# A change to a kernel

A Trainium2 kernel in raw Bass. Each change is traced through the code before it is run; then its result is given, and at the end why.

## The inputs

From the reference program:

~~~python
kernel_name = 'mk_gnn_preln_d4_gnn_r8_7f565c'
~~~

The reference program's inputs, by name, type and shape:

~~~text
x: float32 [6250, 64]
src: int32 [200000]
dst: int32 [200000]
edge_attr_32: float32 [200000, 32]
L0_gnn_Wq: float32 [64, 64]
L0_gnn_bq: float32 [64]
L0_gnn_Wk: float32 [64, 64]
L0_gnn_bk: float32 [64]
L0_gnn_Wv: float32 [64, 64]
L0_gnn_bv: float32 [64]
L0_gnn_Wo: float32 [64, 64]
L0_gnn_bo: float32 [64]
L0_gnn_Wf: float32 [64, 64]
L0_gnn_bf: float32 [64]
L0_gnn_gamma: float32 [64]
L0_gnn_beta: float32 [64]
L1_gnn_W: float32 [64, 64]
L1_gnn_b: float32 [64]
L2_gnn_W1: float32 [64, 160]
L2_gnn_b1: float32 [64]
L2_gnn_W2: float32 [64, 64]
L2_gnn_b2: float32 [64]
L2_gnn_w_ih: float32 [192, 64]
L2_gnn_w_hh: float32 [192, 64]
L2_gnn_b_ih: float32 [192]
L2_gnn_b_hh: float32 [192]
~~~

## The kernel

This version passes the check below. Parts that the changes do not touch are left out, as marked.

~~~python
from contextlib import ExitStack
import concourse.bass as bass
from concourse import mybir
ALU = mybir.AluOpType
ACT = mybir.ActivationFunctionType
AX = mybir.AxisListType
F32 = mybir.dt.float32
BF16 = mybir.dt.bfloat16
I32 = mybir.dt.int32
P = 128
NODES, EDGES, D, DE = 6250, 200000, 64, 32
HEADS, DH = 4, 16
TILES = -(-NODES // P)
NPAD = TILES * P
FULL = NODES // P
REST = NODES - FULL * P
CHUNKS = -(-EDGES // P)
EPAD = CHUNKS * P
U = 4
R = 4
STEPS = -(-(CHUNKS + TILES - 1) // (U * R)) * U * R
ROUNDS = STEPS // (U * R)
SB = -(-(STEPS + U * R) // P)
SPAD = SB * P
NTAB = 4 * -(-SB // 4)
N_WEIGHTS = 29
GT = 7
NR = TILES // GT
PARTS = ((0, 4), (4, NR))
PART_TILES = [slice(a * GT, b * GT) for a, b in PARTS]
LAG = TILES - 1
W0 = D + HEADS + 1
SCALE = float(D) ** -0.5
CLIP = 5.0 / SCALE
EPS = 1e-5
BIG = 1 << 16
OUTSIDE = 1000.0
TILE_BITS, CHUNK_BITS = 64, 2048
OROWS = 125
OLEN = EDGES // OROWS
assert OROWS * OLEN == EDGES and OLEN <= TILES * W0
assert TILES % GT == 0 and TILES <= TILE_BITS and CHUNKS <= CHUNK_BITS and REST > 0
def build_gnn(nc, x, src, dst, attr, wq, bq, wk, bk, wv, bv, wo, bo, wf, bf, gamma, beta,
              w_gcn, b_gcn, w1t, b1, w2t, b2, wiht, whht, bih, bhh, out):
    with ExitStack() as ctx:
        def sb(name, shape, dt=F32):
            return ctx.enter_context(nc.sbuf_tensor(name, shape, dt))
        def sem(name):
            return ctx.enter_context(nc.semaphore(name))
        def dram(name, shape, dt=F32):
            return nc.dram_tensor(name, shape, dt).ap()
# ... lines 52 to 61 left out
        acc = sb("acc", [P, U, TILES * W0])
        cnt = sb("cnt", [P, TILES])
# ... lines 64 to 73 left out
        gat = sb("gat", [P, R, U, 2 * D])
# ... lines 75 to 80 left out
        attT = sb("attT", [P, 2, P])
        olo = oht[:, :, :, :].rearrange("p a u n -> p (a u n)").bitcast(BF16).rearrange("p (k u n) -> p k u n", k=R, u=U)
        ohi = prod[:, :, :].rearrange("p a n -> p (a n)").bitcast(BF16)[:, 0:R * U * TILES].rearrange("p (k u n) -> p k u n", k=R, u=U)
        hb = gat[:, :, :, :].rearrange("p k u d -> p (k u d)")[:, 0:2 * GT * D].rearrange("p (m t d) -> p m t d", m=2, t=GT)
        hT = sb("hT", [D + 1, 2, GT * P])
        ident = sb("ident", [P, P])
        iota_i, iota = sb("iota_i", [P, P], I32), sb("iota", [P, P])
        step_i, step = sb("step_i", [P, SB], I32), sb("step", [P, SB])
        zeros = sb("zeros", [P, U * W0])
        zerob = sb("zerob", [P, P], BF16)
        ones = sb("ones", [1, P])
        padi = sb("padi", [1, 2, P], I32)
        w_kvqf = sb("w_kvqf", [D + 1, 4 * D])
        w_o, w_g = sb("w_o", [D + 1, D]), sb("w_g", [D + 1, D])
        w_pq, w_m = sb("w_pq", [D + 1, 2 * D]), sb("w_m", [D + 1, D])
        w_i, w_h = sb("w_i", [D + 1, 4 * D]), sb("w_h", [D + 1, 4 * D])
        w_e = sb("w_e", [P, U * D])
        brow, bc = sb("brow", [1, 4 * D]), sb("bc", [P, 4 * D])
        CW = CHUNKS
        flat = acc[:, :, :].rearrange("p u n -> p (u n)")
        WIN = LAG + P
# ... lines 102 to 117 left out
        fell = sb("fell", [P, 1])
# ... lines 119 to 123 left out
        keys, same, before, below = (acc[:, 3, n * P:(n + 1) * P] for n in range(2, 6))
# ... lines 125 to 128 left out
        ps = ctx.enter_context(nc.psum_tensor("ps", [P, 8, 512], F32))
# ... lines 130 to 135 left out
        s_x, s_w, s_copy, s_pad = sem("x_loaded"), sem("weights_loaded"), sem("edges_copied"), sem("edges_padded")
# ... lines 137 to 141 left out
        s_bc = sem("broadcast_done")
        s_bcc = sem("table_block_copied")
        s_bcs = sem("broadcast_rows_copied")
# ... lines 145 to 151 left out
        s_d = sem("vector_chain")
        s_var, s_sd = sem("variances_ready"), sem("deviations_ready")
        s_stage, s_table = sem("table_staged"), sem("table_stored")
        s_gates, s_gact = sem("gates_ready"), sem("gates_done")
        s_hist = sem("sources_counted")
        s_fin, s_out = sem("result_ready"), sem("result_stored")
        NPROD = 6
        PJ = [dict(ready=sem(f"proj{n}_input"), hb=sem(f"proj{n}_staged"), tr=sem(f"proj{n}_turned"),
                   ht=sem(f"proj{n}_turned_copied"), mm=sem(f"proj{n}_product"), ev=sem(f"proj{n}_taken"))
              for n in range(NPROD)]
# ... lines 162 to 164 left out
        L = [dict({key: sem(f"l{n}_{name}") for key, name in names.items()}, land=[sem(f"l{n}_landed{k}") for k in range(R)])
# ... lines 166 to 169 left out
        def proj_specs():
            flats = stage[:, :, :].rearrange("p a n -> p (a n)")
            kv = flats.rearrange("p (t c) -> p t c", c=2 * D)
            gates = flat[:, 0:TILES * 4 * D].rearrange("p (t c) -> p t c", c=4 * D)
            pst = stage[:, 0, :].rearrange("p (t c) -> p t c", c=D)
            one = lambda a, w, width: [(a, w, [(0, width, True, True)])]
            both = [(y, w_i, [(0, 3 * D, True, False)]), (h, w_h, [(0, 2 * D, False, True), (3 * D, 4 * D, False, True)])]
            return [
                (one(h, w_kvqf, 4 * D), 4 * D, [(0, 2 * D, kv), (2 * D, 3 * D, q), (3 * D, 4 * D, y)]),
                (one(h, w_o, D), D, [(0, D, pst)]),
                (one(h, w_g, D), D, [(0, D, y)]),
                (one(h, w_pq, 2 * D), 2 * D, [(0, D, pst), (D, 2 * D, q)]),
                (both, 4 * D, [(0, 4 * D, gates)]),
                (one(y, w_m, D), D, [(0, D, pst)]),
            ]
        SPEC = proj_specs()
        outp = ps[:, 2:6, :].rearrange("p b (j c) -> p (b j) c", c=4 * D)
        def wait_last(eng, semaphore, count):
            if not isinstance(count, int) or count > 0:
                eng.wait_ge(semaphore, count)
        def round_tiles(a, i):
            return a[:, bass.ds(i * GT, GT), :]
        def proj_pe(pe, n, part):
            s, srcs, width = PJ[n], SPEC[n][0], SPEC[n][1]
            M = len(srcs)
            with pe.Fori(*PARTS[part]) as i:
                for m in range(M):
                    staged, copied = pe.to_reg(i * M + m + 1), pe.to_reg(i * M + m)
                    pe.wait_ge(s_pool, 2)
                    pe.wait_ge(s["hb"], staged)
                    if m > 0:
                        pe.wait_ge(s["ht"], copied)
                    for t in range(GT):
                        mm = nc.tensor.transpose(ps[0:D, t // 4, (t % 4) * P:(t % 4 + 1) * P], hb[:, m, t, :], ident[:, :])
                    mm.then_inc(s["tr"], 1)
                pe.wait_ge(s["ht"], (i + 1) * M)
                for t in range(GT):
                    for m, (_, w, spans) in enumerate(srcs):
                        for a, b, start, stop in spans:
                            mm = nc.tensor.matmul(outp[:, t, a:b], hT[:, m, t * P:(t + 1) * P], w[:, a:b],
                                                  start=start, stop=stop, skip_group_check=M > 1)
                mm.then_inc(s["mm"], 1)
        def proj_act(act, n, part):
            s, srcs, _, dests = PJ[n], *SPEC[n]
            M = len(srcs)
            def stage_tiles(i):
                for m, (a, _, _) in enumerate(srcs):
                    nc.scalar.copy(hb[:, m, :, :], round_tiles(a, i)).then_inc(s["hb"], 1)
            def body(i, more):
                for m in range(M):
                    act.wait_ge(s["tr"], i * M + m + 1)
                    nc.scalar.copy(hT[0:D, m, 0:4 * P], ps[0:D, 0, :])
                    nc.scalar.copy(hT[0:D, m, 4 * P:GT * P], ps[0:D, 1, 0:(GT - 4) * P]).then_inc(s["ht"], 1)
                if more:
                    stage_tiles(i + 1)
                act.wait_ge(s["mm"], i + 1)
                for a, b, to in dests:
                    ins = nc.scalar.copy(round_tiles(to, i)[:, :, 0:b - a], outp[:, 0:GT, a:b])
                ins.then_inc(s["ev"], 1)
            first, end = PARTS[part]
            act.wait_ge(s["ready"], part + 1)
            stage_tiles(first)
            with act.Fori(first, end - 1) as i:
                body(i, True)
            body(end - 1, False)
        def edge_pool(pool, n, table, width, free):
            s = L[n]
            with pool.Fori(0, ROUNDS) as i:
                for k in range(R):
                    count = pool.to_reg(i * R + k + 1)
                    pool.wait_ge(s_table, 32 * (n + 1))
                    pool.wait_ge(s[free], count)
                    pool.wait_ge(s["idx"], count)
                    for u in range(U):
                        nc.gpsimd.indirect_dma_start(
                            gat[:, k, u, 0:width], None, table,
                            bass.IndirectOffsetOnAxis(ap=idx[:, k, u:u + 1], axis=0)).then_inc(s["land"][k], 16)
        def first_indices(act, n):
            act.wait_ge(s_bcc, NTAB // 4)
            for k in range(R):
                nc.scalar.copy(idx[:, k, :], sidx[:, k * U:(k + 1) * U]).then_inc(L[n]["idx"], 1)
        def next_indices(act, n, i, k):
            act.wait_ge(L[n]["land"][k], (i + 1) * 16 * U)
            act.wait_ge(s_bcc, NTAB)
            nc.scalar.copy(idx[:, k, :], sidx[:, bass.ds((i * R + k + R) * U, U)]).then_inc(L[n]["idx"], 1)
        def one_hot(dve, n, i, k, extra=False):
            kk = k % R
            at = (i * R + k) * U
# ... lines 258 to 268 left out
        def tile_of(eng, packed, u):
            return nc.s_assert_within(eng.snap((packed >> (6 * u)) & (TILE_BITS - 1)), 0, TILES - 1,
                                      skip_runtime_bounds_check_because="tiles are clamped where they are packed")
        def load_tiles(eng, g):
            packed = eng.value_load(tpk[0:1, bass.ds(g + 2, 1)])
            return [tile_of(eng, packed, u) for u in range(U)]
        def accumulate(dve, n, g, k, lag, places, width, us=range(U)):
            s, bank = L[n], (k + lag) % 2
            if us[0] == 0:
                dve.wait_ge(s["agg"], g + R + 1 - lag)
                dve.wait_ge(s["acc"], g + 1)
            for u in us:
                a = acc[:, u, bass.ds(places[u] * width, width)]
                ins = nc.vector.tensor_tensor(a, a, ps[:, 4 + bank, u * width:(u + 1) * width], ALU.add)
            if us[-1] == U - 1:
                ins.then_inc(s["acc"], 1)
        def zero_acc(dve, n, width, us=U):
            nc.vector.memset(acc[:, 0:us, 0:TILES * width], 0.0).then_inc(L[n]["acc"], 1)
        def zero_acc_act(act, us, width):
            return nc.scalar.copy(acc[:, us, 0:TILES * width], zeros[:, 0:1].unsqueeze(2).to_broadcast([P, us.stop - us.start, TILES * width]))
        def zero_sums(pe, n, lag, width):
            pe.wait_ge(L[n]["acc"], 1)
            nc.tensor.matmul(ps[:, 4 + lag % 2, 0:U * width], zeros[:, 0:P], zeros[:, 0:U * width],
                             start=True, stop=True).then_inc(L[n]["agg"], R + 1 - lag)
        def zero_group(dve, n):
            s = L[n]
            nc.vector.memset(oh[:, R - 1, :, :], 0.0)
            if n == 0:
                nc.vector.memset(gat[:, R - 1, :, :], 0.0)
            nc.vector.memset(msg[:, 1, :, 0:W0 - 1], 0.0).then_inc(s["exp"], 1)
            nc.vector.memset(small[:, 0, 0:1], 0.0).then_inc(s["used"], R - 1 if n == 0 else R)
        def sum_edges(pe, n, g, k, width, rhs):
            pe.wait_ge(L[n]["acc"], g + 1)
            for u in range(U):
                mm = nc.tensor.matmul(ps[:, 4 + k % 2, u * width:(u + 1) * width], oh[:, k, u, :], rhs(u),
                                      start=True, stop=True)
            return mm
        def sum_messages(pe, n, g, k1, width):
            s = L[n]
            if n == 0:
                pe.wait_ge(s["used"], g + R)
            else:
                pe.wait_ge(s["exp"], g + 1)
            sum_edges(pe, n, g, k1, width, lambda u: msg[:, k1 % 2, u, 0:width]).then_inc(s["agg"], 1)
        def turn_onehot(pe, n, at, kk, b):
            for u in range(U):
                mm = nc.tensor.transpose(ps[:, b, u * P:(u + 1) * P], oh[:, kk, u, :], ident[:, :])
            mm.then_inc(L[n]["t"], 1)
        def dst_rows(pe, n, i, k, first):
            b = k % 2
            places = load_tiles(pe, i * R + k)
            pe.wait_ge(L[n]["oht"], i * R + k + 1)
            if first is not None:
                first()
            qf = q[:, :, :].rearrange("p t d -> p (t d)")
            for u in range(U):
                mm = nc.tensor.matmul(ps[:, 2 + b, u * D:(u + 1) * D], oht[:, b, u, :],
                                      qf[:, bass.ds(places[u] * D, D)], start=first is None, stop=True,
                                      skip_group_check=True)
            mm.then_inc(L[n]["qe"], 1)
        col = lambda a: a.rearrange("(p o) -> p o", o=1)
        WHOLE = EDGES // P
        LEFT = EDGES - WHOLE * P
        def chunks_of(eng, body):
            body(0, P)
            with eng.Fori(1, WHOLE) as c:
                body(c, P)
            if LEFT:
                body(WHOLE, LEFT)
        def sort_sp(sp):
            def count(c, n):
                wait_last(sp, S1["put"], c * 16)
                sp.dma_start(key_i[0:n, :], col(dst[bass.ds(c * P, n)]), allow_slow_non_contiguous=True).then_inc(S1["load"], 16)
                sp.dma_start(keys_i[0:n, 0:n], dst[bass.ds(c * P, n)].rearrange("(o a) -> o a", o=1).to_broadcast([n, n])).then_inc(S1["load"], 16)
# ... lines 343 to 352 left out
            def place(c, n):
                for put in S2["put"]:
                    wait_last(sp, put, c * 16)
                sp.dma_start(key_i[0:n, :], col(dst[bass.ds(c * P, n)]), allow_slow_non_contiguous=True).then_inc(S2["load"], 16)
                sp.dma_start(src_i[0:n, :], col(src[bass.ds(c * P, n)]), allow_slow_non_contiguous=True).then_inc(S2["more"], 16)
                sp.dma_start(attr_c[0:n, :], attr[bass.ds(c * P, n), :]).then_inc(S2["more"], 16)
# ... lines 359 to 367 left out
            def after(semaphore, count):
                count = count if isinstance(count, int) else pool.to_reg(count)
                pool.wait_ge(s_pool, 5)
                pool.wait_ge(semaphore, count)
            def count(c, n):
                after(S1["load"], (c + 1) * 32)
                nc.gpsimd.indirect_dma_start(seen[0:n, :], None, row(counts), at(key_i[0:n, :])).then_inc(S1["seen"], 16)
                after(S1["new"], c + 1)
                nc.gpsimd.indirect_dma_start(row(counts), at(idx_i[0:n, :]), fresh[0:n, :], None).then_inc(S1["put"], 16)
            def place(c, n):
                after(S2["load"], (c + 1) * 16)
                nc.gpsimd.indirect_dma_start(seen[0:n, :], None, row(counts), at(key_i[0:n, :])).then_inc(S2["seen"], 16)
                after(S2["more"], (c + 1) * 32)
                pool.wait_ge(S2["pos"], c + 1)
                for put, to, of in zip(S2["put"], (row(dst_s), row(src_s), attr_s), (key_i, src_i, attr_c)):
                    nc.gpsimd.indirect_dma_start(to, at(pos_i[0:n, :]), of[0:n, :], None).then_inc(put, 16)
# ... lines 384 to 390 left out
        def sort_dve(dve):
            v = nc.vector
            LINKS = 8
            def count(c, n):
                done = [0]
                def link(ins):
                    done[0] += 1
                    ins.then_inc(S1["chain"], 1)
                    dve.wait_ge(S1["chain"], c * LINKS + done[0])
# ... lines 400 to 414 left out
            def place(c, n):
                dve.wait_ge(S2["seen"], (c + 1) * 16)
                v.tensor_tensor(pos_i[0:n, :], ranks[0:n, bass.ds(c, 1)], seen[0:n, :], ALU.add).then_inc(S2["pos"], 1)
            done = [0]
            def link(ins):
                done[0] += 1
                ins.then_inc(S1["scanned"], 1)
                dve.wait_ge(S1["scanned"], done[0])
# ... lines 423 to 425 left out
            chunks_of(dve, count)
            dve.wait_ge(S1["row"], 32)
            zrow = h[0:1, :, :].rearrange("p t d -> p (t d)")
            link(v.memset(zrow, 0.0))
# ... lines 430 to 439 left out
        def _(sp):
            sp.wait_ge(s_const, 1)
            sp.dma_start(crow_i[0:1, 0, :], dst.rearrange("(a o) -> o a", a=EDGES)[:, 0:EDGES:P], allow_slow_non_contiguous=True).then_inc(s_ends, 16)
            sp.dma_start(crow_i[0:1, 1, 0:CHUNKS - 1], dst.rearrange("(a o) -> o a", a=EDGES)[:, P - 1:EDGES:P], allow_slow_non_contiguous=True).then_inc(s_ends, 16)
            sp.dma_start(crow_i[0:1, 1, CHUNKS - 1:CHUNKS], dst[EDGES - 1:EDGES].rearrange("(o a) -> o a", o=1)).then_inc(s_ends, 16)
            sp.dma_start(order_i, dst.rearrange("(a b) -> a b", b=OLEN)).then_inc(s_order, 16)
            sp.dma_start(next_i[0:OROWS - 1, :], dst.rearrange("(a b) -> a b", b=OLEN)[1:OROWS, 0:1], allow_slow_non_contiguous=True).then_inc(s_order, 16)
            for t0, t1, r in ((0, FULL, P), (FULL, TILES, REST)):
                part = x[t0 * P:t0 * P + (t1 - t0 - 1) * P + r, :].rearrange("(t p) f -> p t f", p=r)
# ... lines 449 to 452 left out
            sp.dma_start(src_s[EDGES:EPAD].rearrange("(o a) -> o a", o=1), padi[0:1, 1, 0:EPAD - EDGES]).then_inc(s_pad, 16)
            wload = [(w_kvqf[0:D, 0:D], wk), (w_kvqf[0:D, D:2 * D], wv), (w_kvqf[0:D, 2 * D:3 * D], wq),
                     (w_kvqf[0:D, 3 * D:4 * D], wf), (w_o[0:D, :], wo), (w_g[0:D, :], w_gcn),
                     (w_pq[0:D, 0:D], w1t[0:D, :]), (w_pq[0:D, D:2 * D], w1t[D:2 * D, :]), (w_m[0:D, :], w2t),
                     (w_i[0:D, 0:3 * D], wiht), (w_h[0:D, 0:2 * D], whht[:, 0:2 * D]),
                     (w_h[0:D, 3 * D:4 * D], whht[:, 2 * D:3 * D])]
            row = lambda v: v.rearrange("(o a) -> o a", o=1)
            wload += [(w_kvqf[D:D + 1, 0:D], row(bk)), (w_kvqf[D:D + 1, D:2 * D], row(bv)),
                      (w_kvqf[D:D + 1, 2 * D:3 * D], row(bq)), (w_kvqf[D:D + 1, 3 * D:4 * D], row(bf)),
                      (w_o[D:D + 1, :], row(bo)), (w_pq[D:D + 1, 0:D], row(b1)), (w_i[D:D + 1, 0:3 * D], row(bih)),
                      (w_h[D:D + 1, 0:2 * D], row(bhh[0:2 * D])), (w_h[D:D + 1, 3 * D:4 * D], row(bhh[2 * D:3 * D]))]
            wload += [(brow[0:1, n * D:(n + 1) * D], row(v)) for n, v in enumerate((gamma, beta, b_gcn, b2))]
            wload += [(w_e[DE * u:DE * (u + 1), D * u:D * (u + 1)], w1t[2 * D:2 * D + DE, :]) for u in range(U)]
            for to, of in wload:
                sp.dma_start(to, of).then_inc(s_w, 16)
            assert len(wload) == N_WEIGHTS
            sp.dma_start(attr_s[0:EDGES, :].rearrange("(a b) f -> a (b f)", b=125), attr.rearrange("(a b) f -> a (b f)", b=125)).then_inc(s_acopy, 16)
            sp.dma_start(attr_s[EDGES:EPAD, :], zeros[0:EPAD - EDGES, 0:DE]).then_inc(s_acopy, 16)
            sp.wait_ge(s_flag, 1)
# ... lines 472 to 479 left out
            def store_rows(table, of, part):
                tiles = PART_TILES[part]
                sp.dma_start(table.rearrange("(t p) f -> p t f", p=P)[:, tiles, :], of[:, tiles, :]).then_inc(s_table, 16)
            staged = stage[:, 0, :].rearrange("p (t f) -> p t f", f=D)
            kv = stage[:, :, :].rearrange("p a n -> p (a n)").rearrange("p (t f) -> p t f", f=2 * D)
            for part, (_, end) in enumerate(PARTS):
                sp.wait_ge(PJ[0]["ev"], end)
                store_rows(kv_rows, kv, part)
            for part in range(2):
                sp.wait_ge(s_stage, part + 1)
                store_rows(rows[0], y, part)
            for part, (_, end) in enumerate(PARTS):
                sp.wait_ge(PJ[3]["ev"], end)
                store_rows(rows[1], staged, part)
            sp.wait_ge(s_packl, 32)
            sp.wait_ge(s_acopy, 32)
            def load_attributes(g, k):
                sp.wait_ge(s_atc, g + 1)
                for half in range(U // 2):
                    at = g * (U // 2) + half
                    packed = sp.value_load(cpk[0:1, at:at + 1] if isinstance(at, int) else cpk[0:1, bass.ds(at, 1)])
                    for e in range(2):
                        c = nc.s_assert_within(sp.snap((packed >> (11 * e)) & (CHUNK_BITS - 1)), 0, CHUNKS - 1,
                                               skip_runtime_bounds_check_because="a count of chunks less one")
                        sp.dma_start(att[:, k, 2 * half + e, :], attr_s[bass.ds(c * P, P), :]).then_inc(s_att[k], 16)
            with sp.Fori(0, ROUNDS) as i:
                for k in range(R):
# ... lines 507 to 519 left out
        def _(pool):
# ... lines 521 to 526 left out
            nc.gpsimd.iota(chunk_no, [[1, CW]], base=0, channel_multiplier=0,
                           allow_small_or_imprecise_dtypes=True).then_inc(s_pool, 1)
            pool.wait_ge(s_flag, 1)
            with pool.If(pool.value_load(unsorted[0:1, 0:1]) > 0):
# ... lines 531 to 534 left out
            for j in range(SB):
                for to, of, landed in ((dg, dst_s, s_eg), (sg, src_s, s_eg2)):
                    nc.gpsimd.indirect_dma_start(
                        to[:, j * P:(j + 1) * P], None, of.rearrange("(c e) -> c e", e=P),
                        bass.IndirectOffsetOnAxis(ap=cs_i[:, j:j + 1], axis=0)).then_inc(landed, 16)
            edge_pool(pool, 0, kv_rows, 2 * D, "used")
            edge_pool(pool, 1, rows[0], D, "agg")
# ... lines 542 to 544 left out
        def _(act):
            roots = iter(range(12))
            def root(part):
                act.wait_ge(s_var, next(roots) + 1)
                nc.scalar.activation(small[:, 3, PART_TILES[part]], small[:, 2, PART_TILES[part]], ACT.Sqrt).then_inc(s_sd, 1)
            def root_of_degrees(rows):
                act.wait_ge(s_var, next(roots) + 1)
                nc.scalar.activation(rd[:, rows, :], rd[:, rows, :], ACT.Sqrt).then_inc(s_sd, 1)
            root(0)
            for n, to in enumerate((off_p, w_p)):
                act.wait_ge(s_bc, n + 1)
                nc.scalar.copy(to[:, P:P + CW], ps[:, 4 * n:4 * n + 4, :].rearrange("p b n -> p (b n)")[:, 0:CW]).then_inc(s_bcs, 1)
            act.wait_ge(s_bc, 3)
            nc.scalar.copy(bc[:, :], ps[:, 7, 0:4 * D]).then_inc(s_bcs, 1)
            proj_act(act, 0, 0)
            root(1)
            proj_act(act, 0, 1)
            for t, to in enumerate((sidx, dloc, slo, shi)):
                for j in range(0, SB, 4):
                    m = min(4, SB - j)
                    n = t * (-(-SB // 4)) + j // 4
                    act.wait_ge(s_tabt, n + 1)
                    nc.scalar.copy(to[:, j * P:(j + m) * P], ps[:, n % 2, 0:m * P]).then_inc(s_bcc, 1)
                if t == 0:
                    first_indices(act, 0)
            zero_acc_act(act, slice(U // 2, U), W0).then_inc(s_half, 1)
            s = L[0]
            act.wait_ge(s["t"], 1)
            nc.scalar.copy(oht[:, 0, :, :], ps[:, 0, :]).then_inc(s["oht"], 1)
            with act.Fori(0, ROUNDS) as i:
                for k in range(R):
                    b = k % 2
                    act.wait_ge(s["t"], i * R + k + 2)
                    nc.scalar.copy(oht[:, 1 - b, :, :], ps[:, 1 - b, :]).then_inc(s["oht"], 1)
                    act.wait_ge(s["clip"], i * R + k + 1)
                    act.wait_ge(s["agg"], i * R + k + 3)
# ... lines 581 to 603 left out
            act.wait_ge(s["t"], 1)
            nc.scalar.copy(oht[:, 0, :, :], ps[:, 0, :]).then_inc(s["oht"], 1)
            act.wait_ge(s_atc, R + 1)
            nc.scalar.copy(attT[:, 0, :], ps[:, 6, 0:P]).then_inc(s["clip"], 1)
            with act.Fori(0, ROUNDS) as i:
                for k in range(R):
                    b = k % 2
                    act.wait_ge(s["t"], i * R + k + 2)
                    nc.scalar.copy(oht[:, 1 - b, :, :], ps[:, 1 - b, :]).then_inc(s["oht"], 1)
                    act.wait_ge(s_atc, i * R + k + 2 + R)
                    nc.scalar.copy(attT[:, 1 - b, :], ps[:, 7 - b, 0:P]).then_inc(s["clip"], 1)
                    act.wait_ge(s["used"], i * R + k + 5)
                    act.wait_ge(s["agg"], i * R + k + 3)
# ... lines 617 to 619 left out
            def sigmoids(part):
                act.wait_ge(PJ[4]["ev"], PARTS[part][1])
                a = gates[:, PART_TILES[part], 0:2 * D]
                nc.scalar.activation(a, a, ACT.Sigmoid).then_inc(s_gact, 1)
            def tanhs(part):
                act.wait_ge(s_gates, part + 1)
                a = gates[:, PART_TILES[part], 2 * D:3 * D]
                nc.scalar.activation(a, a, ACT.Tanh).then_inc(s_gact, 1)
            for part in range(2):
                proj_act(act, 5, part)
            proj_act(act, 4, 0)
            sigmoids(0)
            proj_act(act, 4, 1)
# ... lines 633 to 645 left out
        def _(pe):
            pe.wait_ge(s_pool, 2)
            pe.wait_ge(s_fell, 1)
            nc.tensor.transpose(ps[0:1, 0, 0:P], fell[:, :], ident[:, :]).then_inc(s_fellt, 1)
            for n in range(2):
                pe.wait_ge(s_rows, n + 1)
                for j in range(4):
                    a, b = j * 512, min(CW, (j + 1) * 512)
                    mm = nc.tensor.matmul(ps[:, 4 * n + j, 0:b - a], ones[:, :], crow[0:1, 2 + n, a:b], start=True, stop=True)
                mm.then_inc(s_bc, 1)
            pe.wait_ge(s_w, 16 * N_WEIGHTS)
            pe.wait_ge(s_bcs, 2)
            nc.tensor.matmul(ps[:, 7, 0:4 * D], ones[:, :], brow[:, :], start=True, stop=True).then_inc(s_bc, 1)
            proj_pe(pe, 0, 0)
            pe.wait_ge(s_pool, 5)
            pe.wait_ge(s_cidx, 1)
            nc.tensor.transpose(ps[0:SB, 6, 0:P], cs[:, 2, :], ident[:, :])
            nc.tensor.transpose(ps[0:SB, 6, P:2 * P], cs[:, 3, :], ident[:, :]).then_inc(s_packt, 1)
            proj_pe(pe, 0, 1)
            for t, of in enumerate((sf, df, lof, hif)):
                pe.wait_ge(s_tabs, t + 1)
                for j in range(0, SB, 4):
# ... lines 668 to 671 left out
                    for e in range(m):
                        mm = nc.tensor.transpose(ps[:, n % 2, e * P:(e + 1) * P], of[:, (j + e) * P:(j + e + 1) * P], ident[:, :])
                    mm.then_inc(s_tabt, 1)
            pe.wait_ge(PJ[0]["ev"], NR)
            pe.wait_ge(s_bcc, NTAB)
            pe.wait_ge(s_packl, 32)
# ... lines 678 to 697 left out
            with pe.Fori(0, ROUNDS) as i:
                for k in range(R):
# ... lines 700 to 702 left out
                    for u in range(U):
                        mm = nc.tensor.matmul(ps[:, 6, 0:TILES], olo[:, k, u, :], ohi[:, k, u, :], start=False, stop=False,
                                              skip_group_check=True)
                    mm.then_inc(s["agg"], 1)
            nc.tensor.matmul(ps[:, 6, 0:TILES], zerob[:, :], zerob[:, 0:TILES], start=False, stop=True,
                             skip_group_check=True).then_inc(s_hist, 1)
            for part in range(2):
                proj_pe(pe, 3, part)
            pe.wait_ge(PJ[3]["ev"], NR)
            s = L[2]
            zero_sums(pe, 2, 2, D)
            pe.wait_ge(s["oh"], 1)
            turn_onehot(pe, 2, 0, 0, 0)
            pe.wait_ge(s_att[0], 16 * U)
            nc.tensor.transpose(ps[:, 6, 0:P], att[:, 0, :, :], ident[:, :]).then_inc(s_atc, 1)
            with pe.Fori(0, ROUNDS) as i:
                for k in range(R):
# ... lines 720 to 727 left out
                    else:
                        pe.wait_ge(s_att[k1], (i + 2) * 16 * U)
                    nc.tensor.transpose(ps[:, 7 - b, 0:P], att[:, k1, :, :], ident[:, :]).then_inc(s_atc, 1)
                    sum_messages(pe, 2, i * R + k, (k - 1) % R, D)
            sum_messages(pe, 2, ROUNDS * R, R - 1, D)
            for part in range(2):
                proj_pe(pe, 5, part)
            for part in range(2):
                proj_pe(pe, 4, part)
            pe.wait_ge(PJ[4]["ev"], NR)
            s = L[3]
            zero_sums(pe, 3, 1, D)
            with pe.Fori(0, ROUNDS) as i:
                for k in range(R):
                    pe.wait_ge(s["oh"], i * R + k + 1)
                    pe.wait_ge(s["land"][k], (i + 1) * 16 * U)
                    sum_edges(pe, 3, i * R + k, k, D, lambda u: gat[:, k, u, 0:D]).then_inc(s["agg"], 1)
        @block.vector
        def _(dve):
            v = nc.vector
            links = [0]
            def link(ins):
                links[0] += 1
                ins.then_inc(s_d, 1)
                dve.wait_ge(s_d, links[0])
# ... lines 753 to 755 left out
            v.memset(padi[0:1, 0, :], BIG)
            v.memset(padi[0:1, 1, :], 0)
            v.memset(hT[D:D + 1, :, :], 1.0)
            for w in (w_g, w_m, w_pq):
                v.memset(w[D:D + 1, :], 0.0)
            for w in (w_i, w_h, w_e):
                v.memset(w[:, :], 0.0)
            v.memset(tpk[0:1, 0:2], 0)
            v.memset(msg[:, :, :, W0 - 1:W0], 1.0)
# ... lines 765 to 770 left out
            link(v.tensor_tensor(falls[0:OROWS - 1, OLEN - 1:OLEN], order_i[0:OROWS - 1, OLEN - 1:OLEN], next_i[0:OROWS - 1, :], ALU.is_gt))
            v.tensor_reduce(fell[0:OROWS, :], falls, AX.X, ALU.max).then_inc(s_fell, 1)
            dve.wait_ge(s_fellt, 1)
            v.tensor_reduce(unsorted[0:1, 0:1], ps[0:1, 0, 0:P], AX.X, ALU.max).then_inc(s_flag, 1)
# ... lines 775 to 800 left out
            def center(a, part, t0, t1):
                sm = lambda n: small[:, n, PART_TILES[part]]
                link(v.tensor_reduce(sm(0), cut(a, part), AX.X, ALU.add))
                link(v.tensor_scalar(sm(0), sm(0), 1.0 / D, None, ALU.mult))
                link(v.tensor_tensor(cut(t0, part), cut(a, part), per_node(small[:, 0, :], part), ALU.subtract))
                link(v.tensor_tensor(cut(t1, part), cut(t0, part), cut(t0, part), ALU.mult))
                link(v.tensor_reduce(sm(2), cut(t1, part), AX.X, ALU.add))
                v.tensor_scalar(sm(2), sm(2), 1.0 / D, EPS, ALU.mult, ALU.add).then_inc(s_var, 1)
                asked[0] += 1
                return asked[0]
            def inverse(part, n):
                dve.wait_ge(s_sd, n)
                link(v.reciprocal(small[:, 1, PART_TILES[part]], small[:, 3, PART_TILES[part]]))
            def norm_relu(part, t0):
                return v.scalar_tensor_tensor(cut(h, part), cut(t0, part), 0.0, per_node(small[:, 1, :], part), ALU.max, ALU.mult)
            def last_sums(n, lag, width):
                for g in range(ROUNDS * R, ROUNDS * R + lag):
                    accumulate(dve, n, g, g % R, lag, load_tiles(dve, g - lag), width)
                dve.wait_ge(L[n]["acc"], ROUNDS * R + lag + 1)
            def edge_sums(part, width, to=None):
                a = [cut(acc[:, u, 0:TILES * width].rearrange("p (t c) -> p t c", c=width), part) for u in range(U)]
                link(v.tensor_tensor(a[0], a[0], a[1], ALU.add))
                link(v.tensor_tensor(a[2], a[2], a[3], ALU.add))
                link(v.tensor_tensor(a[0] if to is None else cut(to, part), a[0], a[2], ALU.add))
                return a[0]
# ... lines 826 to 884 left out
            def weigh_values(g, k1):
                c = k1 % 2
                dve.wait_ge(s["exp"], g + 1)
                v.tensor_tensor(
                    msg[:, c, :, 0:D].rearrange("p u (h d) -> p u h d", d=DH),
                    gat[:, k1, :, D:2 * D].rearrange("p u (h d) -> p u h d", d=DH),
                    msg[:, c, :, D:D + HEADS].unsqueeze(3).to_broadcast([P, U, HEADS, DH]), ALU.mult).then_inc(s["used"], 1)
# ... lines 892 to 917 left out
                                z1[:, tiles, :].unsqueeze(3).to_broadcast([P, n, HEADS, DH]), ALU.mult).then_inc(PJ[1]["ready"], 1)
# ... lines 919 to 959 left out
            for part in range(2):
# ... lines 961 to 969 left out
                inverse(part, n)
                norm_relu(part, tmp0).then_inc(PJ[3]["ready"], 1)
            s = L[2]
            dve.wait_ge(s_sd, degrees)
# ... lines 974 to 977 left out
            with dve.Fori(0, ROUNDS) as i:
                for k in range(R):
# ... lines 980 to 986 left out
                    v.tensor_tensor(prod[:, b, :].rearrange("p (u d) -> p u d", d=D), ps[:, 2 + b, 0:U * D].rearrange("p (u d) -> p u d", d=D),
                                    gat[:, k, :, 0:D], ALU.add).then_inc(s["used"], 1)
                    accumulate(dve, 2, g, k, 2, places, D)
            last_sums(2, 2, D)
            for part in range(2):
                edge_sums(part, D, y)
                v.tensor_tensor(cut(tmp1, part), per_node(cnt[:, :], part), per_feature(3, part), ALU.mult).then_inc(PJ[5]["ready"], 1)
            dve.wait_ge(PJ[5]["ready"], 2)
            for part, (_, end) in enumerate(PARTS):
                dve.wait_ge(PJ[5]["ev"], end)
                v.tensor_tensor(cut(y, part), cut(tmp0, part), cut(tmp1, part), ALU.add).then_inc(PJ[4]["ready"], 1)
            gates = flat[:, 0:TILES * 4 * D].rearrange("p (t c) -> p t c", c=4 * D)
            gate = lambda n, part: cut(gates[:, :, n * D:(n + 1) * D], part)
            def blend(part):
                dve.wait_ge(s_gact, (2, 4)[part])
                t0 = cut(tmp0, part)
                link(v.tensor_tensor(t0, cut(h, part), gate(2, part), ALU.subtract))
                link(v.tensor_tensor(t0, t0, gate(1, part), ALU.mult))
                link(v.tensor_tensor(t0, t0, gate(2, part), ALU.add))
                link(v.tensor_tensor(cut(xs, part), cut(xs, part), t0, ALU.add))
# ... lines 1007 to 1012 left out
            blend(1)
            v.memset(fell[:, :], 0.0).then_inc(s_free, 1)
            for part in range(2):
                inverse(part, center(xs, part, tmp0, tmp1))
                link(norm_relu(part, tmp0))
                v.tensor_tensor(cut(tmp0, part), cut(h, part), per_node(rd[:, 2, :], part), ALU.mult).then_inc(s_stage, 1)
            s = L[3]
            one_hot(dve, 3, 0, 0)
# ... lines 1021 to 1028 left out
            for part in range(2):
                a0, t0 = edge_sums(part, D), cut(tmp1, part)
                link(v.tensor_tensor(t0, a0, per_node(rd[:, 1, :], part), ALU.mult))
                v.tensor_tensor(cut(xs, part), cut(xs, part), t0, ALU.add).then_inc(s_fin, 1)
_L0 = ["Wq", "bq", "Wk", "bk", "Wv", "bv", "Wo", "bo", "Wf", "bf", "gamma", "beta"]
def kernel(**inputs):
# ... lines 1035 to 1038 left out
    arrays = {n: inputs[n] for n in ("x", "src", "dst", "edge_attr_32")}
    arrays |= {n: inputs["L0_gnn_" + n] for n in _L0}
    arrays |= {"W_gcn": inputs["L1_gnn_W"], "b_gcn": inputs["L1_gnn_b"]}
    for n in ("W1", "b1", "W2", "b2", "w_ih", "w_hh", "b_ih", "b_hh"):
        a = _np.asarray(inputs["L2_gnn_" + n])
        arrays["e_" + n] = a.T if a.ndim == 2 else a
    order = ["x", "src", "dst", "edge_attr_32", *_L0, "W_gcn", "b_gcn", "e_W1", "e_b1", "e_W2", "e_b2", "e_w_ih", "e_w_hh", "e_b_ih", "e_b_hh"]
    nc = _bacc.Bacc("TRN2", target_bir_lowering=False, num_devices=1)
    given, args = {}, []
    for n in order:
        a = _np.ascontiguousarray(arrays[n])
        given[f"in_{n}"] = a
        args.append(nc.dram_tensor(f"in_{n}", a.shape, _mybir.dt.from_np(a.dtype), kind="ExternalInput").ap())
    args.append(nc.dram_tensor("out_0", (NODES, D), F32, kind="ExternalOutput").ap())
# ... lines 1053 to 1056 left out
~~~

## The check

Each version is built for the chip and then run in the instruction-level simulator with its race detector on. The run must end, and the outputs must be finite and agree with the reference within bounds. A version can fail by a data race, a semaphore race, a deadlock, NaN or inf, wrong values, a read of memory that it has not written, or a refusal by the build. The simulator fills memory that was never written with NaN and refuses most reads of bytes that still belong to an earlier tile.

## Change 1, to the kernel above

~~~diff
--- before.py
+++ after.py
@@ -41,7 +41,7 @@
 assert OROWS * OLEN == EDGES and OLEN <= TILES * W0
 assert TILES % GT == 0 and TILES <= TILE_BITS and CHUNKS <= CHUNK_BITS and REST > 0
 def build_gnn(nc, x, src, dst, attr, wq, bq, wk, bk, wv, bv, wo, bo, wf, bf, gamma, beta,
-              w_gcn, b_gcn, w1t, b1, w2t, b2, wiht, whht, bih, bhh, out):
+              w_gcn, b_gcn, w1t, b1, w2, b2, wiht, whht, bih, bhh, out):
     with ExitStack() as ctx:
         def sb(name, shape, dt=F32):
             return ctx.enter_context(nc.sbuf_tensor(name, shape, dt))
@@ -81,8 +81,9 @@
         attT = sb("attT", [P, 2, P])
         olo = oht[:, :, :, :].rearrange("p a u n -> p (a u n)").bitcast(BF16).rearrange("p (k u n) -> p k u n", k=R, u=U)
         ohi = prod[:, :, :].rearrange("p a n -> p (a n)").bitcast(BF16)[:, 0:R * U * TILES].rearrange("p (k u n) -> p k u n", k=R, u=U)
-        hb = gat[:, :, :, :].rearrange("p k u d -> p (k u d)")[:, 0:2 * GT * D].rearrange("p (m t d) -> p m t d", m=2, t=GT)
-        hT = sb("hT", [D + 1, 2, GT * P])
+        tiles_at = lambda at, width: gat[:, :, :, :].rearrange("p k u d -> p (k u d)")[:, at:at + GT * width].rearrange("p (t d) -> p t d", d=width)
+        hb, hb_sums = tiles_at(0, D), tiles_at(GT * D, D + 2)
+        hT = sb("hT", [D + 2, 2, GT * P])
         ident = sb("ident", [P, P])
         iota_i, iota = sb("iota_i", [P, P], I32), sb("iota", [P, P])
         step_i, step = sb("step_i", [P, SB], I32), sb("step", [P, SB])
@@ -92,10 +93,10 @@
         padi = sb("padi", [1, 2, P], I32)
         w_kvqf = sb("w_kvqf", [D + 1, 4 * D])
         w_o, w_g = sb("w_o", [D + 1, D]), sb("w_g", [D + 1, D])
-        w_pq, w_m = sb("w_pq", [D + 1, 2 * D]), sb("w_m", [D + 1, D])
-        w_i, w_h = sb("w_i", [D + 1, 4 * D]), sb("w_h", [D + 1, 4 * D])
+        w_pq, w_h = sb("w_pq", [D + 1, 2 * D]), sb("w_h", [D + 1, 4 * D])
+        w_2, w_i, w_s = sb("w_2", [D, D + 1]), sb("w_i", [D, 3 * D]), sb("w_s", [D + 2, 3 * D])
         w_e = sb("w_e", [P, U * D])
-        brow, bc = sb("brow", [1, 4 * D]), sb("bc", [P, 4 * D])
+        brow, bc = sb("brow", [1, 3 * D]), sb("bc", [P, 3 * D])
         CW = CHUNKS
         flat = acc[:, :, :].rearrange("p u n -> p (u n)")
         WIN = LAG + P
@@ -155,7 +156,7 @@
         s_gates, s_gact = sem("gates_ready"), sem("gates_done")
         s_hist = sem("sources_counted")
         s_fin, s_out = sem("result_ready"), sem("result_stored")
-        NPROD = 6
+        NPROD = 5
         PJ = [dict(ready=sem(f"proj{n}_input"), hb=sem(f"proj{n}_staged"), tr=sem(f"proj{n}_turned"),
                    ht=sem(f"proj{n}_turned_copied"), mm=sem(f"proj{n}_product"), ev=sem(f"proj{n}_taken"))
               for n in range(NPROD)]
@@ -172,15 +173,15 @@
             kv = flats.rearrange("p (t c) -> p t c", c=2 * D)
             gates = flat[:, 0:TILES * 4 * D].rearrange("p (t c) -> p t c", c=4 * D)
             pst = stage[:, 0, :].rearrange("p (t c) -> p t c", c=D)
-            one = lambda a, w, width: [(a, w, [(0, width, True, True)])]
-            both = [(y, w_i, [(0, 3 * D, True, False)]), (h, w_h, [(0, 2 * D, False, True), (3 * D, 4 * D, False, True)])]
+            one = lambda a, w, width: [(a, hb, D, D + 1, w, [(0, width, True, True)])]
+            both = [(y, hb_sums, D + 2, D + 2, w_s, [(0, 3 * D, True, False)]),
+                    (h, hb, D, D + 1, w_h, [(0, 2 * D, False, True), (3 * D, 4 * D, False, True)])]
             return [
                 (one(h, w_kvqf, 4 * D), 4 * D, [(0, 2 * D, kv), (2 * D, 3 * D, q), (3 * D, 4 * D, y)]),
                 (one(h, w_o, D), D, [(0, D, pst)]),
                 (one(h, w_g, D), D, [(0, D, y)]),
                 (one(h, w_pq, 2 * D), 2 * D, [(0, D, pst), (D, 2 * D, q)]),
                 (both, 4 * D, [(0, 4 * D, gates)]),
-                (one(y, w_m, D), D, [(0, D, pst)]),
             ]
         SPEC = proj_specs()
         outp = ps[:, 2:6, :].rearrange("p b (j c) -> p (b j) c", c=4 * D)
@@ -190,36 +191,38 @@
         def round_tiles(a, i):
             return a[:, bass.ds(i * GT, GT), :]
         def proj_pe(pe, n, part):
-            s, srcs, width = PJ[n], SPEC[n][0], SPEC[n][1]
+            s, srcs = PJ[n], SPEC[n][0]
             M = len(srcs)
             with pe.Fori(*PARTS[part]) as i:
-                for m in range(M):
+                for m, (_, to, width, _, _, _) in enumerate(srcs):
                     staged, copied = pe.to_reg(i * M + m + 1), pe.to_reg(i * M + m)
                     pe.wait_ge(s_pool, 2)
                     pe.wait_ge(s["hb"], staged)
                     if m > 0:
                         pe.wait_ge(s["ht"], copied)
                     for t in range(GT):
-                        mm = nc.tensor.transpose(ps[0:D, t // 4, (t % 4) * P:(t % 4 + 1) * P], hb[:, m, t, :], ident[:, :])
+                        mm = nc.tensor.transpose(ps[0:width, t // 4, (t % 4) * P:(t % 4 + 1) * P], to[:, t, :], ident[:, :])
                     mm.then_inc(s["tr"], 1)
                 pe.wait_ge(s["ht"], (i + 1) * M)
                 for t in range(GT):
-                    for m, (_, w, spans) in enumerate(srcs):
+                    for m, (_, _, _, k, w, spans) in enumerate(srcs):
                         for a, b, start, stop in spans:
-                            mm = nc.tensor.matmul(outp[:, t, a:b], hT[:, m, t * P:(t + 1) * P], w[:, a:b],
+                            mm = nc.tensor.matmul(outp[:, t, a:b], hT[0:k, m, t * P:(t + 1) * P], w[:, a:b],
                                                   start=start, stop=stop, skip_group_check=M > 1)
                 mm.then_inc(s["mm"], 1)
         def proj_act(act, n, part):
             s, srcs, _, dests = PJ[n], *SPEC[n]
             M = len(srcs)
             def stage_tiles(i):
-                for m, (a, _, _) in enumerate(srcs):
-                    nc.scalar.copy(hb[:, m, :, :], round_tiles(a, i)).then_inc(s["hb"], 1)
+                for a, to, width, _, _, _ in srcs:
+                    if width > D:
+                        nc.scalar.copy(to[:, :, D:D + 1], cnt[:, bass.ds(i * GT, GT)].unsqueeze(2))
+                    nc.scalar.copy(to[:, :, 0:D], round_tiles(a, i)).then_inc(s["hb"], 1)
             def body(i, more):
-                for m in range(M):
+                for m, (_, _, width, _, _, _) in enumerate(srcs):
                     act.wait_ge(s["tr"], i * M + m + 1)
-                    nc.scalar.copy(hT[0:D, m, 0:4 * P], ps[0:D, 0, :])
-                    nc.scalar.copy(hT[0:D, m, 4 * P:GT * P], ps[0:D, 1, 0:(GT - 4) * P]).then_inc(s["ht"], 1)
+                    nc.scalar.copy(hT[0:width, m, 0:4 * P], ps[0:width, 0, :])
+                    nc.scalar.copy(hT[0:width, m, 4 * P:GT * P], ps[0:width, 1, 0:(GT - 4) * P]).then_inc(s["ht"], 1)
                 if more:
                     stage_tiles(i + 1)
                 act.wait_ge(s["mm"], i + 1)
@@ -453,19 +456,20 @@
             sp.dma_start(src_s[EDGES:EPAD].rearrange("(o a) -> o a", o=1), padi[0:1, 1, 0:EPAD - EDGES]).then_inc(s_pad, 16)
             wload = [(w_kvqf[0:D, 0:D], wk), (w_kvqf[0:D, D:2 * D], wv), (w_kvqf[0:D, 2 * D:3 * D], wq),
                      (w_kvqf[0:D, 3 * D:4 * D], wf), (w_o[0:D, :], wo), (w_g[0:D, :], w_gcn),
-                     (w_pq[0:D, 0:D], w1t[0:D, :]), (w_pq[0:D, D:2 * D], w1t[D:2 * D, :]), (w_m[0:D, :], w2t),
-                     (w_i[0:D, 0:3 * D], wiht), (w_h[0:D, 0:2 * D], whht[:, 0:2 * D]),
+                     (w_pq[0:D, 0:D], w1t[0:D, :]), (w_pq[0:D, D:2 * D], w1t[D:2 * D, :]), (w_2[:, 0:D], w2),
+                     (w_i[:, :], wiht), (w_h[0:D, 0:2 * D], whht[:, 0:2 * D]),
                      (w_h[0:D, 3 * D:4 * D], whht[:, 2 * D:3 * D])]
             row = lambda v: v.rearrange("(o a) -> o a", o=1)
             wload += [(w_kvqf[D:D + 1, 0:D], row(bk)), (w_kvqf[D:D + 1, D:2 * D], row(bv)),
                       (w_kvqf[D:D + 1, 2 * D:3 * D], row(bq)), (w_kvqf[D:D + 1, 3 * D:4 * D], row(bf)),
-                      (w_o[D:D + 1, :], row(bo)), (w_pq[D:D + 1, 0:D], row(b1)), (w_i[D:D + 1, 0:3 * D], row(bih)),
+                      (w_o[D:D + 1, :], row(bo)), (w_pq[D:D + 1, 0:D], row(b1)), (w_s[D + 1:D + 2, :], row(bih)),
                       (w_h[D:D + 1, 0:2 * D], row(bhh[0:2 * D])), (w_h[D:D + 1, 3 * D:4 * D], row(bhh[2 * D:3 * D]))]
-            wload += [(brow[0:1, n * D:(n + 1) * D], row(v)) for n, v in enumerate((gamma, beta, b_gcn, b2))]
+            wload += [(brow[0:1, n * D:(n + 1) * D], row(v)) for n, v in enumerate((gamma, beta, b_gcn))]
             wload += [(w_e[DE * u:DE * (u + 1), D * u:D * (u + 1)], w1t[2 * D:2 * D + DE, :]) for u in range(U)]
             for to, of in wload:
                 sp.dma_start(to, of).then_inc(s_w, 16)
-            assert len(wload) == N_WEIGHTS
+            sp.dma_start(w_2[:, D:D + 1], b2.rearrange("(a o) -> a o", o=1), allow_slow_non_contiguous=True).then_inc(s_w, 16)
+            assert len(wload) + 1 == N_WEIGHTS
             sp.dma_start(attr_s[0:EDGES, :].rearrange("(a b) f -> a (b f)", b=125), attr.rearrange("(a b) f -> a (b f)", b=125)).then_inc(s_acopy, 16)
             sp.dma_start(attr_s[EDGES:EPAD, :], zeros[0:EPAD - EDGES, 0:DE]).then_inc(s_acopy, 16)
             sp.wait_ge(s_flag, 1)
@@ -555,7 +559,8 @@
                 act.wait_ge(s_bc, n + 1)
                 nc.scalar.copy(to[:, P:P + CW], ps[:, 4 * n:4 * n + 4, :].rearrange("p b n -> p (b n)")[:, 0:CW]).then_inc(s_bcs, 1)
             act.wait_ge(s_bc, 3)
-            nc.scalar.copy(bc[:, :], ps[:, 7, 0:4 * D]).then_inc(s_bcs, 1)
+            nc.scalar.copy(w_s[0:D + 1, :], ps[0:D + 1, 7, 3 * D:6 * D])
+            nc.scalar.copy(bc[:, :], ps[:, 7, 0:3 * D]).then_inc(s_bcs, 1)
             proj_act(act, 0, 0)
             root(1)
             proj_act(act, 0, 1)
@@ -625,8 +630,6 @@
                 act.wait_ge(s_gates, part + 1)
                 a = gates[:, PART_TILES[part], 2 * D:3 * D]
                 nc.scalar.activation(a, a, ACT.Tanh).then_inc(s_gact, 1)
-            for part in range(2):
-                proj_act(act, 5, part)
             proj_act(act, 4, 0)
             sigmoids(0)
             proj_act(act, 4, 1)
@@ -655,7 +658,8 @@
                 mm.then_inc(s_bc, 1)
             pe.wait_ge(s_w, 16 * N_WEIGHTS)
             pe.wait_ge(s_bcs, 2)
-            nc.tensor.matmul(ps[:, 7, 0:4 * D], ones[:, :], brow[:, :], start=True, stop=True).then_inc(s_bc, 1)
+            nc.tensor.matmul(ps[:, 7, 0:3 * D], ones[:, :], brow[:, :], start=True, stop=True)
+            nc.tensor.matmul(ps[0:D + 1, 7, 3 * D:6 * D], w_2[:, :], w_i[:, :], start=True, stop=True, skip_group_check=True).then_inc(s_bc, 1)
             proj_pe(pe, 0, 0)
             pe.wait_ge(s_pool, 5)
             pe.wait_ge(s_cidx, 1)
@@ -731,8 +735,6 @@
                     sum_messages(pe, 2, i * R + k, (k - 1) % R, D)
             sum_messages(pe, 2, ROUNDS * R, R - 1, D)
             for part in range(2):
-                proj_pe(pe, 5, part)
-            for part in range(2):
                 proj_pe(pe, 4, part)
             pe.wait_ge(PJ[4]["ev"], NR)
             s = L[3]
@@ -756,9 +758,9 @@
             v.memset(padi[0:1, 0, :], BIG)
             v.memset(padi[0:1, 1, :], 0)
             v.memset(hT[D:D + 1, :, :], 1.0)
-            for w in (w_g, w_m, w_pq):
+            for w in (w_g, w_pq):
                 v.memset(w[D:D + 1, :], 0.0)
-            for w in (w_i, w_h, w_e):
+            for w in (w_h, w_e):
                 v.memset(w[:, :], 0.0)
             v.memset(tpk[0:1, 0:2], 0)
             v.memset(msg[:, :, :, W0 - 1:W0], 1.0)
@@ -988,13 +990,11 @@
                                     gat[:, k, :, 0:D], ALU.add).then_inc(s["used"], 1)
                     accumulate(dve, 2, g, k, 2, places, D)
             last_sums(2, 2, D)
+            link(v.memset(hb_sums[:, :, D + 1:D + 2], 1.0))
             for part in range(2):
                 edge_sums(part, D, y)
-                v.tensor_tensor(cut(tmp1, part), per_node(cnt[:, :], part), per_feature(3, part), ALU.mult).then_inc(PJ[5]["ready"], 1)
-            dve.wait_ge(PJ[5]["ready"], 2)
-            for part, (_, end) in enumerate(PARTS):
-                dve.wait_ge(PJ[5]["ev"], end)
-                v.tensor_tensor(cut(y, part), cut(tmp0, part), cut(tmp1, part), ALU.add).then_inc(PJ[4]["ready"], 1)
+                v.memset(fell[:, :], 0.0).then_inc(PJ[4]["ready"], 1)
+                dve.wait_ge(PJ[4]["ready"], part + 1)
             gates = flat[:, 0:TILES * 4 * D].rearrange("p (t c) -> p t c", c=4 * D)
             gate = lambda n, part: cut(gates[:, :, n * D:(n + 1) * D], part)
             def blend(part):
@@ -1041,7 +1041,7 @@
     arrays |= {"W_gcn": inputs["L1_gnn_W"], "b_gcn": inputs["L1_gnn_b"]}
     for n in ("W1", "b1", "W2", "b2", "w_ih", "w_hh", "b_ih", "b_hh"):
         a = _np.asarray(inputs["L2_gnn_" + n])
-        arrays["e_" + n] = a.T if a.ndim == 2 else a
+        arrays["e_" + n] = a.T if a.ndim == 2 and n != "W2" else a
     order = ["x", "src", "dst", "edge_attr_32", *_L0, "W_gcn", "b_gcn", "e_W1", "e_b1", "e_W2", "e_b2", "e_w_ih", "e_w_hh", "e_b_ih", "e_b_hh"]
     nc = _bacc.Bacc("TRN2", target_bir_lowering=False, num_devices=1)
     given, args = {}, []
~~~

### Trace

1. The hunks, in order:
   - Parameter `w2t` becomes `w2`.
   - `hb` is split into `hb` and `hb_sums` (width 66), both views of `gat`. `hT` grows to 66 partitions.
   - `w_m` goes; `w_2` [64,65] and `w_s` [66,192] arrive, and `w_i` shrinks to [64,192]. `brow` and `bc` shrink to 192 columns.
   - `NPROD` falls to 5 and spec 5 goes. Specs become six-tuples, and `proj_pe`/`proj_act` use per-source buffers, widths and K.
   - Weight loads change, with one extra column DMA of `b2`.
   - ACT copies `w_s` from bank 7. The `proj_act(act, 5, …)` and `proj_pe(pe, 5, …)` loops go.
   - PE writes bank 7 columns 0:192 and 192:384.
   - DVE drops the `w_m` and `w_i` memsets, sets the ones column of `hb_sums`, and replaces the `PJ[5]` handshakes with two `PJ[4]["ready"]` increments.
   - `kernel` leaves W2 untransposed.

2. Algebra. The old path was y = S·W2ᵀ + cnt·b2, then y·wiht + bih. The new product `matmul(ps[0:D + 1, 7, …], w_2, w_i)` gives w_2ᵀ·w_i: rows 0..63 are W2ᵀ·wiht, since `w2` arrives untransposed, and row 64 is b2·wiht. Row 65 of `w_s` is bih by DMA. `hb_sums` columns are S (0..63), cnt (64) and 1 (65). The sum matches the old formula.

3. Weight count. The first list has 12, the second 9, brow 3 and w_e 4, which is 28. The `b2` column adds one, giving 29 = `N_WEIGHTS`, so `16 * N_WEIGHTS` is still reached. `w_2` is fully written by columns 0:64 and 64:65, and `w_i` by one load. `w_s` rows 0..64 come from ACT and row 65 from the DMA, so those writes are disjoint and complete. The omitted part of `kernel` passes arguments on; the visible `order` keeps W2's position.

4. Bank 7. PE waits `s_bcs` >= 2 before both matmuls. Columns total 384, within 512. The second `start=True` clears the bank's written-bits, as the Trainium skill's PSUM page says, but not data, and the first product is finished and accumulates no more. `s_bc` rises on the second matmul, and matmuls complete in program order by that skill's TensorE page. ACT waits `s_bc` 3, then makes both copies. Legal: the output starts at partition 0, M = 65, K = 64.

5. Staging bounds. `gat` holds 4*4*128 = 2048 elements per partition. `hb` is 0..447, and `hb_sums` starts at 448 and has 7*66 = 462 elements, ending at 909. No overlap and no overrun. Each trip writes columns 0:64 and 64 on ACT, and column 65 is set once by DVE before `PJ[4]["ready"]`. Could a gather overwrite column 65? Layer 3's gathers wait on `s_table` 128, whose last stores follow `s_stage` after the blends, which themselves need proj 4. Closed by `pool.wait_ge(s_table, 32 * (n + 1))`.

6. `hT` row 64 of m=0 changes from ones to cnt in proj 4. Does a later projection need the ones? PE's printed tail after proj 4 has only `zero_sums(pe, 3, …)` and the edge loop, so nothing reads it as ones afterwards. m=1 keeps row 64 = 1, since its copy writes 0:64 only. K = 66 meets `w_s` with 66 partitions; K = 65 meets the others.

7. Loop handshakes, M=2. At i=0, hb 1 and tr 1, then ht 1 lets m=1 transpose into banks 0 and 1, then ht 2, products, mm 1. At i=3, staged values are 7 and 8. The last trip of part 1, i=6, uses 13 and 14. Staging i+1 follows both `tr` waits, so `hb_sums` is not overwritten before being transposed. These counts agree.

8. Removed waits. With proj 5 went DVE's `dve.wait_ge(PJ[5]["ready"], 2)` and the `PJ[5]["ev"]` waits. Formerly every `PJ[4]["ready"]` increment came after both `edge_sums` calls. The new text is:
   `for part in range(2): edge_sums(part, D, y)`, then `v.memset(fell…).then_inc(PJ[4]["ready"], 1)` and `dve.wait_ge(PJ[4]["ready"], part + 1)`.
   So ready = 1 is signalled after `edge_sums(0)` and before `edge_sums(1)`. The added wait only holds DVE for its own memset.

9. Does proj 4 part 0 touch anything `edge_sums(1)` uses? Its destination is `gates = flat[:, 0:TILES * 4 * D]`, and `flat` is `acc[:, :, :]` flattened: 49*256 = 12544 elements. `edge_sums(1)` reads `acc[:, u, 0:TILES * D]` for tiles 28..48, and rewrites it for u=0 and u=2. With 49*69 = 3381 elements per u, these are flat ranges:
   - u=0: 1792..3135
   - u=1: 5173..6516
   - u=2: 8554..9897
   - u=3: 11935..13278

   ACT in proj 4 part 0 writes gates for tiles 0..27, which is 0..7167. By round: i=0 writes 0..1791 (just misses u=0); i=1 writes 1792..3583 (covers the u=0 range); i=2 writes 3584..5375 and i=3 5376..7167, which together cover the u=1 range.

10. Is there an order between them? ACT waits `act.wait_ge(s["ready"], part + 1)` = 1 for part 0, then only `tr` and `mm`, both raised by PE. PE waits `s_pool`, `hb` and `ht`, none raised by DVE after `edge_sums(1)`. ready = 2 is asked for only at `proj_act(act, 4, 1)`, after all four rounds and the sigmoid. `edge_sums(1)` does not wait for ACT either. Therefore ACT's writes at i=1..3, and the in-place sigmoids on tiles 0..27, are unordered with DVE's reads and writes of `acc`. DVE would probably finish first, but no semaphore says so. Formerly the gap was harmless because proj 5's destination was `stage`, outside `acc`.

11. Other places, briefly. `y` for part 1 is read only after ready 2. `bc` index 3 is used only in the removed line among those printed. SBUF growth is one fp32 element (832 old against 833 new), small. Deciding lines here are all printed, save the body of `cut`, whose tiles follow `PART_TILES` by its use with `small`.

12. Weighing: the algebra, counts and staging hold. The forecast is a data race on `acc`/`gates`: DVE's part-1 sums against ACT's part-0 gate evacuation. Wrong values are possible only if timing falls badly, while the missing order exists on every schedule, so the detector should report it first.

Verdict before the run: it fails with a data race (chance of passing: 7 in 100).

### Result

The version failed with a data race.

~~~text
RaceCondition: Single-core race (core 0)
WRITE(acc) without proper synchronization with prior op READ(acc) which is DVE instruction #9104, but this WRITE is only synchronized with DVE instructions through #9101.
Prior Instruction I-4651 : DVE TensorTensor wait:S[vector_chain]>=119 out=[dt.float32@y_set+1792:[[3136, 128], [1, 1344]]] in=[dt.float32@acc_set+1792:[[13524, 128], [1, 1344]], dt.float32@acc_set+8554:[[13524, 128], [1, 1344]]] op=AluOpType.add  update:S[vector_chain]++1
Current Instruction I-1705 : ACT TensorCopy out=[dt.float32@acc_set:R[Activation_tmp_1712][[13524, 128], [1, 1792]]] in=[dt.float32@ps_set+1024:[[4096, 128], [1, 1792]]]  update:S[proj4_taken]++1
~~~

## Trying a fix

Steps 8 to 10 found this fault: DVE's `y_set+1792` add is the third link of `edge_sums(1)` and reads `acc_set+1792`, and ACT's `proj4_taken` copy writes it without being ordered after that read. `PJ[4]["ready"]` must first rise after both parts' sums.

~~~diff
--- before.py
+++ after.py
@@ -994,6 +994,6 @@
             for part in range(2):
                 edge_sums(part, D, y)
-                v.memset(fell[:, :], 0.0).then_inc(PJ[4]["ready"], 1)
-                dve.wait_ge(PJ[4]["ready"], part + 1)
+            v.memset(fell[:, :], 0.0).then_inc(PJ[4]["ready"], 2)
+            dve.wait_ge(PJ[4]["ready"], 2)
             gates = flat[:, 0:TILES * 4 * D].rearrange("p (t c) -> p t c", c=4 * D)
             gate = lambda n, part: cut(gates[:, :, n * D:(n + 1) * D], part)
~~~

Each `edge_sums` ends in a linked add, so one increment of 2 after the loop follows every read and write of `acc` by the sums. It satisfies ACT's waits for 1 and for 2, and from the `edge_sums` calls to this increment DVE waits for nothing that ACT supplies, so no deadlock arises. The remaining risk is a fault hidden by the first, in the 66-row staging, the folded weights or left-out lines; the traced counts and algebra make that unlikely. Chance of passing: 87 in 100.

The patched version passed the check.

The run confirms that one increment of 2 after both `edge_sums` calls closes the race; the patched version was not run on a chip. It adds more order than needed: part 0's staging, transposes and products now also wait for the part 1 sums. "`PJ[4]["ready"]` must first rise after both parts' sums" is too strong: a wait for count 2 in `proj_act`, before projection 4's first copy to `gates`, would also do.

## Why change 1 failed

The deciding rule is in the Trainium skill's architecture page: engines synchronize only through semaphores, and unsynchronized access to the same memory is a real hazard. Before the change, `dve.wait_ge(PJ[5]["ready"], 2)` preceded both `PJ[4]["ready"]` increments, and projection 5 wrote `stage`, not `acc`. A chip could compute wrong values if ACT ran ahead.

The trace in hindsight. The forecast was right: step 9 decided it with the overlapping `acc` ranges, and step 10 with the missing order. The 1344 elements are 21 tiles of 64, which settles step 11's doubt about `cut`. Step 5 rests partly on left-out lines: the layer 3 `edge_pool` call and the layer 3 SP stores after `s_stage` are not printed. The sigmoids that step 10 names come after the count of 2 in the patched version, so it orders them too.

To carry over. When a change removes an intermediate stage and signals readiness per part, check whether the consumer's output aliases a buffer that the producer still reads or writes for a later part, and which semaphore count covers that later use.
